# A change to a kernel

A Trainium2 kernel in raw Bass. Each change is traced through the code before it is run; then its result is given, and at the end why.

## The inputs

From the reference program:

~~~python
kernel_name = 'mk_sandwich_d1_jaxref_r4_667b44'
~~~

The reference program's inputs, by name, type and shape:

~~~text
L0_attn_x: float32 [2, 2048, 256]
L0_attn_Wq: float32 [1024, 256]
L0_attn_Wk: float32 [1024, 256]
L0_attn_Wv: float32 [1024, 256]
L0_attn_Wa: float32 [1024, 256]
L0_attn_ba: float32 [1024]
L0_attn_Wb: float32 [16, 256]
L0_attn_bb: float32 [16]
L0_attn_Wg: float32 [16, 256]
L0_attn_bg: float32 [16]
L0_attn_WaR: float32 [1024, 256]
L0_attn_baR: float32 [1024]
L0_attn_Wo: float32 [256, 1024]
L0_attn_ln_w: float32 [256]
L0_attn_ln_b: float32 [256]
L0_ffn_router_w: float32 [64, 256]
L0_ffn_e_bias: float32 [64]
L0_ffn_Wg: float32 [64, 256, 128]
L0_ffn_Wu: float32 [64, 256, 128]
L0_ffn_Wd: float32 [64, 128, 256]
L0_ffn_SWg: float32 [256, 256]
L0_ffn_SWu: float32 [256, 256]
L0_ffn_SWd: float32 [256, 256]
~~~

## The kernel

This version passes the check below. Parts that the changes do not touch are left out, as marked.

~~~python
# ... lines 1 to 4 stand in the diff
ALU = mybir.AluOpType
ACT = mybir.ActivationFunctionType
F32 = mybir.dt.float32
AX_X = mybir.AxisListType.X
P = 128
C = 64
NB = 6
NW = 2
# ... lines 13 to 16 left out
E = 64
# ... lines 18 to 21 left out
TILES = 320
TABLE = TILES * P + P
BLOCKS = 32
X_RING = 6
Y_RING = 3
ROW = 256 + 1
TAIL = 5600
PACK = 2 * 257 + 256
# ... lines 30 to 36 left out
def order_of_jobs(n, chunks):
    front, route = n + 1 < chunks, n >= 1
# ... lines 39 to 51 left out
class Order:
    def __init__(self, chunks):
        self.chunks = chunks
        self.engine, self.emptied, self.done, self.before = {}, {}, {}, {}
        self.place = {}
        for table, banks in ((SMALL, range(NB)), (WIDE, range(NB, NB + NW))):
            seen, user = collections.Counter(), {}
            signalled, ready = 0, collections.deque(banks)
            for n in range(-1, chunks):
                for kind, i in order_of_jobs(n, chunks):
# ... lines 62 to 70 left out
                    self.before[n, name] = user.get(bank)
                    self.emptied[n, name] = seen[table[kind]]
# ... lines 73 to 84 stand in the diff
    stored = sum(blank_before(m + 1) - blank_before(m) for m in range(n % 3, n + 1, 3))
    eng.wait_ge(t.sem[f"blank{n % 3}_stored"], 16 * stored)
def need(eng, t, name, value):
    if value > 0:
        eng.wait_ge(t.sem[name], value)
def wait_done(eng, t, o, n, name):
    eng.wait_ge(t.sem["front_mm" if o.engine[n, name][0] else "mm_done"], o.done[n, name])
def wait_emptied(eng, t, o, n, name):
    front, engine = o.engine[n, name]
    if engine == "out":
        eng.wait_ge(t.sem["out_emptied"], o.emptied[n, name])
    else:
        eng.wait_ge(t.sem["front_" + engine if front else engine + "_emptied"], o.emptied[n, name])
class Tensors:
    pass
def semaphores(nc, ctx, names):
    sems = {n: ctx.enter_context(nc.semaphore(n)) for n in names}
    return sems, [sems[n] for n in names]
def alloc_shared(nc, ctx):
    t = Tensors()
    def sb(name, shape, dtype=F32):
        return ctx.enter_context(nc.sbuf_tensor(name, shape, dtype))
    t.ident = sb("ident", [P, P])
    t.ps = [ctx.enter_context(nc.psum_tensor(f"bank{i}", [P, 512], F32)) for i in range(8)]
    names = ["consts_loaded", "x_loaded", "x_res_loaded",
             "mm_done", "front_mm", "dve_emptied", "act_emptied", "out_emptied", "front_dve", "front_act",
             "dve_link", "act_link", "ln_var_ready", "ln_guess_ready", "xhat_ready", "x2_made", "y_normed", "res_ready",
             "keys_squared", "norm_ready", "bg_exp_ready", "beta_ready", "key_ready",
             "coef_ready", "act_diag", "pool_diag", "restart_ready", "queries_made",
             "N_ready", "T_ready", "inv_s_ready", "inv_r_ready", "B_ready", "BR_ready", "PR_flipped", "PR_done", "O_flipped", "O_begun", "O_done",
             "scan_done", "log_ready", "dec_ready", "plus_made", "states_ready", "pool_link", "xf_ready",
# ... lines 116 to 123 stand in the diff
    t.sem, t.sems = semaphores(nc, ctx, names)
    return t
def alloc_tail(nc, ctx, t):
    def sb(name, shape, dtype=F32):
        return ctx.enter_context(nc.sbuf_tensor(name, shape, dtype))
# ... lines 129 to 132 left out
    take = carve(t.tail, TAIL)
# ... lines 134 to 137 left out
    t.shg, t.shu, t.shd = (take(512).rearrange("p (k n) -> p k n", n=256) for i in range(3))
    t.sh_sig, t.sh_h, t.sh_y = take(2 * P), take(2 * P), take(256)
    t.upper, t.ones_sq = take(P), take(P)
    t.rw = take(2 * E).rearrange("p (k n) -> p k n", n=E)
    (t.sel, t.sel_sum, t.place, t.score, t.sfc, t.work, t.page_at, t.room, t.page_top, t.total, t.rank, t.fresh,
     t.shift, pages0, pages1) = (take(E) for i in range(15))
    t.pages = [pages0, pages1]
    t.place8 = take(TOP)
    t.e_bias, t.top = take(E), take(E).rearrange("p (g n) -> p g n", n=8)
    t.gsum, t.gtop, t.grep, t.gmask = (take(8) for i in range(4))
    t.wsum = take(2)
# ... lines 149 to 159 stand in the diff
    t.bg_bias = sb("bg_bias", [P, 2, 16])
    t.lnw, t.lnb = sb("lnw", [P, 2]), sb("lnb", [P, 2])
    t.eye = sb("eye", [P, C])
# ... lines 163 to 182 stand in the diff
    t.pq = sb("pq", [P, 2, 16, C])
    t.rqplus = sb("rqplus", [P, 16, C])
    t.V, t.KRt = sb("V", [P, 16, C]), sb("KRt", [P, 16, C])
    t.bgz = sb("bgz", [P, 2, 16])
    t.beta = [sb(f"beta{i}", [P, 2, 16]) for i in range(2)]
    t.L = [sb("L_s", [P, 16, C]), sb("L_r", [P, 16, C])]
    t.T, t.N, t.Z = (sb(n, [P, 32, Q]) for n in ("T", "N", "Z"))
    t.D = t.T
    t.tri, t.step = sb("tri", [P, Q, Q]), sb("step", [P, 256])
    t.inv = [sb("inv_s", [P, 16, C]), sb("inv_r", [P, 16, C])]
    t.pqT = sb("pqT", [P, 16, 2, C])
    t.rqT = sb("rqT", [P, 16, C])
    t.kT = [sb("kT_s", [P, 16, C]), sb("kT_r", [P, 16, C])]
    t.B, t.U = sb("B", [P, 16, C]), sb("U", [P, 16, C])
    t.BR = sb("BR", [P, 16, C])
def alloc_weights(nc, ctx, t):
    t.more = ctx.enter_context(nc.sbuf_tensor("more", [P, 544], F32))
    t.tile_expert = ctx.enter_context(nc.sbuf_tensor("tile_expert", [1, 3 * P], I32))
    t.w = ctx.enter_context(nc.sbuf_tensor("w", [P, E, PACK], F32))
def alloc_experts(t):
    take = carve(t.tail, TAIL)
    t.x_slot = [take(ROW) for i in range(X_RING)]
    t.y_slot = [take(256) for i in range(Y_RING)]
    t.xT_slot, t.h_slot, t.hT_slot, t.sig_slot = ([take(n) for i in range(3)] for n in (2 * P, P, P, P + 1))
    t.term = [take(256) for i in range(4)]
    t.x2_row = take(256)
    take = carve(t.more, 544)
    t.total_row = [take(256) for i in range(2)]
    t.share, t.fin_stats, t.fin_mv, t.fin_tmp = take(8), take(6), take(2), take(2)
# ... lines 212 to 253 left out
    link(nc.vector.match_replace(out=t.grep[:], in_to_replace=t.gtop[:], in_values=t.gsum[:], imm_value=-BIG))
# ... lines 255 to 257 left out
def route_best(nc, t, link):
    link(nc.vector.max(t.gtop[:], t.sfc[:]))
    link(nc.vector.match_replace(out=t.work[:], in_to_replace=t.gtop[:], in_values=t.sfc[:], imm_value=-BIG))
    link(nc.vector.tensor_scalar(t.sel[:], t.work[:], -BIG, None, ALU.is_equal))
    nc.vector.tensor_tensor(t.sel_sum[:], t.sel_sum[:], t.sel[:], ALU.add).then_inc(t.sem["sel_ready"], 1)
def route_weights(nc, t, link, row):
    link(nc.vector.tensor_tensor(t.work[:], t.sel[:], t.score[:], ALU.mult))
# ... lines 265 to 274 stand in the diff
    link(nc.vector.scalar_tensor_tensor(out=t.shift[:], in0=after[:], scalar=float(P), in1=t.page_top[:],
                                        op0=ALU.mult, op1=ALU.subtract))
    nc.vector.tensor_tensor(t.rank[:], t.rank[:], t.page_at[:], ALU.add)
    link(nc.vector.tensor_tensor(t.place[:], t.place[:], t.shift[:], ALU.mult))
    nc.vector.tensor_tensor(t.shift[:], t.shift[:], t.fresh[:], ALU.mult)
    link(nc.vector.tensor_tensor(t.place[:], t.place[:], t.rank[:], ALU.add))
    nc.vector.scalar_tensor_tensor(out=t.room[:], in0=t.fresh[:], scalar=float(P), in1=t.room[:],
                                   op0=ALU.mult, op1=ALU.add)
    link(nc.vector.scalar_tensor_tensor(out=t.place[:], in0=t.place[:], scalar=1.0, in1=t.sel[:],
                                        op0=ALU.add, op1=ALU.mult))
    link(nc.vector.tensor_tensor(t.page_at[:], t.page_at[:], t.shift[:], ALU.add))
    nc.vector.scalar_tensor_tensor(out=t.page_top[:], in0=t.page_at[:], scalar=float(P), in1=t.room[:],
                                   op0=ALU.add, op1=ALU.add)
# ... lines 288 to 297 left out
def wait_scattered(eng, t, count, which=range(TOP)):
    for k in which:
        eng.wait_ge(t.sem[f"scattered{k}"], 16 * count)
# ... lines 301 to 316 left out
        mm = nc.tensor.matmul(ps[:, 0:256], t.sh_h[:, P * half:P * half + P], t.shd[:, half, :],
                              start=(half == 0), stop=(half == 1))
    return mm
def rank_matmuls(nc, t, ps):
    nc.tensor.matmul(ps[:, 0:E], t.upper[:, :], t.sel[:], start=True, stop=True)
    return nc.tensor.matmul(ps[:, E:2 * E], t.ones_sq[:, :], t.sel_sum[:], start=True, stop=True)
# ... lines 323 to 341 left out
        mm = nc.tensor.matmul(ps[:, 256 * m:256 * m + 256], t.ones_pair[:, :],
                              squares[:, 512 * i + 256 * m:512 * i + 256 * m + 256], start=True, stop=True)
    return mm
def key_norms(nc, t, link, sums):
    link(nc.scalar.activation(sums, sums, ACT.Ln, bias=t.tiny[:, 1:2]))
# ... lines 347 to 366 left out
def attention(nc, t, chunks, X, d):
    o = Order(chunks)
    with nc.Block() as block:
# ... lines 370 to 373 left out
        def _(sp):
            def blank_pages(n, begin, end):
                for i in range(begin, end):
                    sp.dma_start(d.table[P * i + 1:P * i + P + 1, :], t.blank[:, :]).then_inc(
                        t.sem[f"blank{n % 3}_stored"], 16)
            for n in range(chunks):
                front, route, ahead = flags(n)
                first = blank_before(n)
                blank_pages(n, first, (3 * first + blank_before(n + 1)) // 4)
                if ahead:
# ... lines 384 to 389 stand in the diff
                    sp.dma_start(t.x_res[C * b:C * b + C, :], X(n, b)).then_inc(t.sem["x_res_loaded"], 16)
                blank_pages(n, (3 * first + blank_before(n + 1)) // 4, (first + blank_before(n + 1)) // 2)
                sp.wait_ge(t.sem["N_ready"], n + 1)
                blank_pages(n, (first + blank_before(n + 1)) // 2, blank_before(n + 1))
                sp.wait_ge(t.sem["sh_ready"], n + 1)
                sp.dma_start(d.sh(n), t.sh_y[:, :]).then_inc(t.sem["sh_stored"], 16)
            sp.wait_ge(t.sem["x_loaded"], 32 * (chunks - 2))
            for n in range(chunks - 3, chunks):
# ... lines 398 to 403 stand in the diff
            def begin(n, name):
                if o.before[n, name]:
                    wait_emptied(pe, t, o, *o.before[n, name])
                return o.bank(t, n, name)
            def four(banks, unit, pairs, first=True, last=True, whole=False, rows=range(8), flip=0):
                for i in rows:
                    for m, (lhsT, rhs) in enumerate(pairs):
                        begin, end = m == 0, m == len(pairs) - 1
                        if whole:
                            begin, end = first and i == rows[0] and begin, last and i == rows[-1] and end
# ... lines 414 to 438 left out
                mm.then_inc(t.sem["front_mm"], 1)
# ... lines 440 to 457 left out
            for n in range(chunks):
                front, route, ahead = flags(n)
# ... lines 460 to 464 left out
                    mm.then_inc(t.sem["front_mm"], 1)
# ... lines 466 to 477 left out
                    gate_matmuls(nc, t, ps).then_inc(t.sem["front_mm"], 1)
# ... lines 479 to 497 left out
                mm.then_inc(t.sem["front_mm"], 1)
# ... lines 499 to 503 left out
                mm.then_inc(t.sem["front_mm"], 1)
# ... lines 505 to 512 left out
                        norm_matmul(nc, t, ps, i).then_inc(t.sem["front_mm"], 1)
                ps = begin(n, "SG")
                shared_up(nc, t, ps).then_inc(t.sem["front_mm"], 1)
# ... lines 516 to 545 left out
                wait_emptied(pe, t, o, n, "X0")
                pe.wait_ge(t.sem["inv_s_ready"], n + 1)
# ... lines 548 to 550 left out
                    ins.then_inc(t.sem["PR_done"], 1)
# ... lines 552 to 554 left out
                ps = begin(n, "SD")
                wait_emptied(pe, t, o, n, "SG")
                shared_down(nc, t, ps).then_inc(t.sem["front_mm"], 1)
                wait_emptied(pe, t, o, n, "X1")
# ... lines 559 to 572 stand in the diff
                for hp in range(8):
                    rows = t.V[:, at_out(hp):at_out(hp) + 2, :].rearrange("p b n -> p (b n)")
                    mm = nc.tensor.matmul(ps[:, 0:256], rows, t.wo[:, hp, :], start=(hp == 0), stop=(hp == 7))
                mm.then_inc(t.sem["mm_done"], 1)
                if front:
# ... lines 578 to 580 left out
        def _(dve):
            links = [0]
            def link(ins):
                links[0] += 1
                ins.then_inc(t.sem["dve_link"], 1)
                dve.wait_ge(t.sem["dve_link"], links[0])
            def mm(n, name):
                wait_done(dve, t, o, n, name)
                return o.bank(t, n, name)
# ... lines 590 to 592 left out
            def masked(n):
                dve.wait_ge(t.sem["coef_ready"], o.base("coef_ready", n + 1))
# ... lines 595 to 597 left out
                                            ALU.mult).then_inc(t.sem["dve_emptied"], 1)
            def running_sum(n, gate):
                dve.wait_ge(t.sem["log_ready"], 2 * n + gate + 1)
                nc.vector.tensor_tensor_scan(t.c[:, gate, :, :].rearrange("p u n -> p (u n)"), t.restart[:],
                                             t.z[:, gate, :], 0.0, ALU.mult, ALU.add).then_inc(t.sem["scan_done"], 1)
            masked(-1)
            for n in range(chunks):
                front, route, ahead = flags(n)
# ... lines 606 to 624 left out
                                            ALU.subtract).then_inc(t.sem["dve_emptied"], 1)
# ... lines 626 to 637 left out
                                            ALU.mult).then_inc(t.sem["dve_emptied"], 1)
# ... lines 639 to 642 left out
                                            ALU.mult).then_inc(t.sem["dve_emptied"], 1)
# ... lines 644 to 660 left out
                    dve.wait_ge(t.sem["PR_done"], 2 * n + h + 1)
                    ps = o.bank(t, n, f"PR{h}")
                    nc.vector.tensor_tensor(r, by_mixed(t.V, h), in_pairs(ps),
                                            ALU.subtract).then_inc(t.sem["dve_emptied"], 1)
# ... lines 665 to 669 left out
                if route:
                    dve.wait_ge(t.sem["sel_ready"], o.base("sel_ready", n + 1))
                    route_weights(nc, t, link, t.xrow[n % 2])
                dve.wait_ge(t.sem["O_begun"], n + 1)
                for h in range(2):
                    ps = mm(n, f"SU{h}")
                    nc.vector.tensor_tensor(by_pair(t.S, h), in_pairs(ps), by_pair(t.S, h),
                                            ALU.add).then_inc(t.sem["dve_emptied"], 1)
                if front:
# ... lines 679 to 681 left out
                    dve.wait_ge(t.sem["dec_ready"], 2 * n + 2)
# ... lines 683 to 685 left out
                    nc.vector.tensor_tensor(t.pq[:, 0, :, 1:C], t.k[:, :, 1:C], t.dec[:, 0, :, 0:C - 1], ALU.mult)
                    nc.vector.tensor_copy(t.pq[:, 0, :, 0:1], t.k[:, :, 0:1])
                for h in range(2):
                    ps = mm(n, f"RU{h}")
                    nc.vector.tensor_tensor(by_pair(t.R, h), in_pairs(ps), by_pair(t.R, h),
                                            ALU.add).then_inc(t.sem["dve_emptied"], 1)
                ps = mm(n, "OUT")
                dve.wait_ge(t.sem["x2_stored"], 16 * n + 16)
                nc.vector.tensor_tensor(t.y[:], ps[:, 0:256], t.res[n % 3][:], ALU.add).then_inc(t.sem["dve_emptied"], 1)
# ... lines 695 to 707 stand in the diff
                    route_record(nc, t, link, n)
                    count_pages(nc, t, n, link)
                wait_emptied(dve, t, o, n, "OUT")
        @block.scalar
        def _(act):
            links = [0]
            def link(ins):
                links[0] += 1
                ins.then_inc(t.sem["act_link"], 1)
                act.wait_ge(t.sem["act_link"], links[0])
            def mm(n, name):
                wait_done(act, t, o, n, name)
                return o.bank(t, n, name)
            def empty(n, name, dst):
                ps = mm(n, name)
                nc.scalar.copy(dst, blk(ps[:, :])).then_inc(t.sem["act_emptied"], 1)
            def front_copy(n, name, dst):
                ps = mm(n, name)
                nc.scalar.copy(dst, blk(ps[:, :])).then_inc(t.sem["front_act"], 1)
# ... lines 727 to 740 left out
            def exp_gate(n, gate):
                for i in range(2):
                    ps = mm(n, f"{'ar'[gate]}{i}")
                    for m in range(4):
                        hp = 4 * i + m
                        ins = nc.scalar.activation(t.z[:, gate, P * hp:P * hp + P], ps[:, P * m:P * m + P], ACT.Exp,
                                                   bias=t.neg_bias[:, gate, hp:hp + 1], scale=-1.0)
                    ins.then_inc(t.sem["front_act"], 1)
# ... lines 749 to 751 left out
            def decays(n, gate):
                act.wait_ge(t.sem["scan_done"], 2 * n + gate + 1)
                link(nc.scalar.activation(t.dec[:, gate, :, :], t.c[:, gate, :, :], ACT.Exp, scale=-1.0))
                nc.scalar.activation(t.c[:, gate, :, :], t.c[:, gate, :, :], ACT.Exp).then_inc(t.sem["dec_ready"], 1)
# ... lines 756 to 775 left out
            for n in range(chunks):
                front, route, ahead = flags(n)
                norms = o.base("ln_var_ready", n)
                need(act, t, "queries_made", o.base("queries_made", n))
                if front:
                    exp_gate(n, 0)
# ... lines 782 to 792 stand in the diff
                    nc.scalar.activation(t.beta[(n + 1) % 2][:], t.bgz[:], ACT.Exp, scale=-1.0).then_inc(t.sem["beta_ready"], 1)
                    log_gate(n, 0)
                if front:
# ... lines 796 to 798 left out
                    need(act, t, "plus_made", o.base("plus_made", n))
                    nc.scalar.activation(t.norms[:], t.k[:].rearrange("p u n -> p (u n)"),
                                         ACT.Square).then_inc(t.sem["keys_squared"], 1)
                ps = mm(n, "RT")
                nc.scalar.copy(t.xfs[:], ps[:, 0:2 * P].rearrange("p (k n) -> p k n", n=P)).then_inc(t.sem["front_act"], 1)
                if ahead:
                    layer_norm(1, norms + 4, t.xhat[:, :], t.res[(n + 2) % 3][:, :]).then_inc(t.sem["xhat_ready"], 1)
# ... lines 806 to 808 left out
                nc.scalar.activation(t.score[:], ps[:, 0:E], ACT.Exp, scale=-1.0).then_inc(t.sem["front_act"], 1)
# ... lines 810 to 812 left out
                if front:
                    front_copy(n, "q0", t.q[:, half[0], :])
                    front_copy(n, "q1", t.q[:, half[1], :])
                    for i in range(2):
                        ps = mm(n, f"NS{i}")
                        nc.scalar.activation(t.norms[:, 512 * i:512 * i + 512], ps[:, :], ACT.Relu,
                                             bias=t.tiny[:, 0:1]).then_inc(t.sem["front_act"], 1)
                    wait_emptied(act, t, o, n, "NS1")
                    key_norms(nc, t, link, t.norms[:])
                if n >= 1:
                    wait_emptied(act, t, o, n - 1, "SG")
                shared_hidden_on_scalar(nc, act, t, link, mm(n, "SG"))
                act.wait_ge(t.sem["N_ready"], n + 1)
# ... lines 826 to 853 stand in the diff
                nc.scalar.copy(t.sh_y[:], ps[:, 0:256]).then_inc(t.sem["front_act"], 1)
                wait_emptied(act, t, o, n, "SD")
                act.sem_inc(t.sem["sh_ready"], 1)
                for h in range(2):
                    empty(n, f"W{h}", t.B[:, half[h], :])
                for h in range(2):
                    act.wait_ge(t.sem["O_done"], 2 * n + h + 1)
                    nc.scalar.copy(t.V[:, half[h], :], blk(o.bank(t, n, f"O{h}")[:, :])).then_inc(t.sem["out_emptied"], 1)
# ... lines 862 to 871 left out
        def _(pool):
# ... lines 873 to 881 left out
            for n in range(chunks):
                front, route, ahead = flags(n)
# ... lines 884 to 916 left out
def first_front(nc, t, X, d, consts, late):
    with nc.Block() as block:
# ... lines 919 to 963 left out
                pool.wait_ge(t.sem["dec_ready"], g + 1)
# ... lines 965 to 974 left out
            def link(ins):
                links[0] += 1
                ins.then_inc(t.sem["dve_link"], 1)
                dve.wait_ge(t.sem["dve_link"], links[0])
# ... lines 979 to 982 left out
                    dve.wait_ge(t.sem["front_mm"], 1)
# ... lines 984 to 997 left out
                    dve.wait_ge(t.sem["front_mm"], 1 + 2 * gate + i + 1)
# ... lines 999 to 1001 left out
                        bc(t.gate_bias[:, gate, 4 * i:4 * i + 4], P), ALU.add).then_inc(t.sem["front_dve"], 1)
# ... lines 1003 to 1007 left out
            dve.wait_ge(t.sem["front_mm"], 10)
# ... lines 1009 to 1014 left out
            dve.wait_ge(t.sem["dec_ready"], 2)
# ... lines 1016 to 1022 left out
            mm.then_inc(t.sem["front_mm"], 1)
# ... lines 1024 to 1031 left out
                    mm.then_inc(t.sem["front_mm"], 1)
# ... lines 1033 to 1038 left out
                mm.then_inc(t.sem["front_mm"], 1)
            pe.wait_ge(t.sem["late_loaded"], 16 * len(late))
            pe.wait_ge(t.sem["front_dve"], 4)
            gate_matmuls(nc, t, t.ps[2]).then_inc(t.sem["front_mm"], 1)
            pe.wait_ge(t.sem["keys_squared"], 1)
            for i in range(2):
                norm_matmul(nc, t, t.ps[i], i).then_inc(t.sem["front_mm"], 1)
        @block.scalar
        def _(act):
            links = [0]
            def link(ins):
                links[0] += 1
                ins.then_inc(t.sem["act_link"], 1)
                act.wait_ge(t.sem["act_link"], links[0])
# ... lines 1053 to 1062 left out
            act.wait_ge(t.sem["front_mm"], 1)
# ... lines 1064 to 1068 left out
            for gate in range(2):
                act.wait_ge(t.sem["front_dve"], 2 * gate + 2)
                link(nc.scalar.activation(t.z[:, gate, :], t.z[:, gate, :], ACT.Exp, scale=-1.0))
                nc.scalar.activation(t.z[:, gate, :], t.z[:, gate, :], ACT.Ln, bias=1.0).then_inc(t.sem["log_ready"], 1)
            for h in range(2):
                act.wait_ge(t.sem["front_mm"], 5 + h + 1)
                ins = nc.scalar.copy(t.k[:, half[h], :], blk(t.ps[4 + h][:, :]))
            ins.then_inc(t.sem["front_act"], 1)
            for h in range(2):
                act.wait_ge(t.sem["front_mm"], 7 + h + 1)
                ins = nc.scalar.copy(t.q[:, half[h], :], blk(t.ps[6 + h][:, :]))
            ins.then_inc(t.sem["front_act"], 1)
            for gate in range(2):
                act.wait_ge(t.sem["scan_done"], gate + 1)
                link(nc.scalar.activation(t.dec[:, gate, :, :], t.c[:, gate, :, :], ACT.Exp, scale=-1.0))
                nc.scalar.activation(t.c[:, gate, :, :], t.c[:, gate, :, :], ACT.Exp).then_inc(t.sem["dec_ready"], 1)
            act.wait_ge(t.sem["front_mm"], 10)
            gate_exp(nc, t, t.ps[2]).then_inc(t.sem["bg_exp_ready"], 1)
            act.wait_ge(t.sem["tiny_ready"], 1)
            sums = t.norms[:]
            for i in range(2):
                act.wait_ge(t.sem["front_mm"], 11 + i)
# ... lines 1091 to 1093 left out
def last_tile(nc, t, d, chunks):
    before, row = t.xrow[(chunks - 1) % 2], t.xrow[chunks % 2]
# ... lines 1096 to 1103 stand in the diff
            def link(ins):
                links[0] += 1
                ins.then_inc(t.sem["dve_link"], 1)
                dve.wait_ge(t.sem["dve_link"], links[0])
# ... lines 1108 to 1114 left out
            nc.vector.tensor_tensor(t.y[:], t.x_res[:], t.y[:], ALU.add).then_inc(t.sem["x2_made"], 1)
# ... lines 1116 to 1120 left out
            route_best(nc, t, link)
            dve.wait_ge(t.sem["sel_ready"], 1)
# ... lines 1123 to 1129 stand in the diff
            link(nc.vector.tensor_copy(t.order_i[:], t.page_order[:]))
            nc.vector.tensor_scalar(t.tab_i[:], t.order_i[:], E - 1, None, ALU.bitwise_and).then_inc(t.sem["tab_ready"], 1)
# ... lines 1132 to 1134 left out
        def _(act):
            links = [0]
            def link(ins):
                links[0] += 1
                ins.then_inc(t.sem["act_link"], 1)
                act.wait_ge(t.sem["act_link"], links[0])
# ... lines 1141 to 1147 left out
            nc.scalar.dma_start(d.x2(chunks), t.y[:, :]).then_inc(t.sem["x2_stored"], 16)
            act.wait_ge(t.sem["front_mm"], 1)
            nc.scalar.copy(t.xfs[:], t.ps[0][:, 0:2 * P].rearrange("p (k n) -> p k n", n=P)).then_inc(
                t.sem["front_act"], 1)
            act.wait_ge(t.sem["front_mm"], 2)
            nc.scalar.activation(t.score[:], t.ps[1][:, 0:E], ACT.Exp, scale=-1.0).then_inc(t.sem["front_act"], 1)
            act.wait_ge(t.sem["front_mm"], 3)
# ... lines 1155 to 1159 left out
            act.wait_ge(t.sem["front_mm"], 5)
# ... lines 1161 to 1168 left out
        def _(pe):
# ... lines 1170 to 1172 left out
            mm.then_inc(t.sem["front_mm"], 1)
# ... lines 1174 to 1176 left out
            mm.then_inc(t.sem["front_mm"], 1)
            shared_up(nc, t, t.ps[3]).then_inc(t.sem["front_mm"], 1)
            pe.wait_ge(t.sem["sel_ready"], 1)
            rank_matmuls(nc, t, t.ps[2]).then_inc(t.sem["front_mm"], 1)
            pe.wait_ge(t.sem["sh_h_ready"], 1)
            shared_down(nc, t, t.ps[5]).then_inc(t.sem["front_mm"], 1)
# ... lines 1183 to 1191 left out
def experts(nc, t, d, out):
    T_bank, gu_bank, hT_bank, y_bank = (0, 1), (2, 3, 4), 5, (6, 7)
    last = TILES + 20
# ... lines 1195 to 1199 left out
    with nc.Block() as block:
        @block.sync
        def _(sp):
# ... lines 1203 to 1209 stand in the diff
                if 0 <= i < TILES:
                    sp.wait_ge(t.sem["y_ready"], i + 1)
                    sp.dma_start(d.y_table[P * i + 1:P * i + P + 1, :], t.y_slot[i % Y_RING]).then_inc(
                        t.sem[f"y_stored{i % Y_RING}"], 16)
                b = block_at(s, 24)
                if b is not None:
                    sp.wait_ge(t.sem["fin_done"], b + 1)
                    for s2 in range(2):
                        sp.dma_start(out[s2, C * b:C * b + C, :], t.total_row[b % 2][C * s2:C * s2 + C, :]).then_inc(
                            t.sem[f"out_stored{b % 2}"], 16)
                b = block_at(s, 10)
                if b is not None:
                    if b >= 2:
                        sp.wait_ge(t.sem[f"out_stored{b % 2}"], 32 * (b // 2))
                    sp.dma_start(t.total_row[b % 2], d.sh(b + 1)).then_inc(t.sem[f"sh_loaded{b % 2}"], 16)
                b = block_at(s, 16)
                if b is not None:
                    need(sp, t, "fin_done", b)
                    sp.dma_start(t.x2_row, d.x2(b + 1)).then_inc(t.sem["x2_loaded"], 16)
            for j in range(2):
                sp.wait_ge(t.sem[f"out_stored{j}"], 32 * (BLOCKS // 2))
        @block.gpsimd
        def _(pool):
            for b in range(BLOCKS):
                for j in range(Y_RING):
                    pool.wait_ge(t.sem[f"y_stored{j}"], 16 * len(range(j, closed(b) + 1, Y_RING)))
                for p in range(TOP // 2):
                    m = TOP // 2 * b + p
                    if m >= 2:
                        pool.wait_ge(t.sem["pair_added"], m - 1)
# ... lines 1240 to 1246 left out
        def _(pe):
            expert = {}
            def transpose(i):
                pe.wait_ge(t.sem[f"row_loaded{i % X_RING}"], 16 * (i // X_RING + 1))
                if i >= 2:
                    pe.wait_ge(t.sem["xT_ready"], i - 1)
# ... lines 1253 to 1255 left out
                mm.then_inc(t.sem["xT_done"], 1)
            def weights(i, begin, n):
                return t.w[:, bass.ds(expert[i], 1), begin:begin + n].rearrange("p o k -> p (o k)")
            def gate_up(i):
                expert[i] = pe.value_load(t.tile_expert[0:1, i:i + 1], min_val=0, max_val=E - 1)
                pe.wait_ge(t.sem["xT_ready"], i + 1)
                if i >= 3:
                    pe.wait_ge(t.sem["h_ready"], i - 2)
# ... lines 1264 to 1267 left out
                mm.then_inc(t.sem["gu_done"], 1)
            def turn(i):
                pe.wait_ge(t.sem["h_ready"], i + 1)
                if i >= 1:
                    pe.wait_ge(t.sem["hT_ready"], i)
                nc.tensor.transpose(t.ps[hT_bank][:, 0:P], t.h_slot[i % 3][:, :], t.ident[:, :]).then_inc(
                    t.sem["hT_done"], 1)
            def down(i):
                pe.wait_ge(t.sem["hT_ready"], i + 1)
                if i >= 2:
                    pe.wait_ge(t.sem["y_ready"], i - 1)
                nc.tensor.matmul(t.ps[y_bank[i % 2]][:, 0:256], t.hT_slot[i % 3][:, :], weights(i, 514, 256),
                                 start=True, stop=True).then_inc(t.sem["y_done"], 1)
            for s in range(TILES + 5):
# ... lines 1282 to 1288 stand in the diff
                    down(s - 5)
                if 4 <= s <= TILES + 3:
                    turn(s - 4)
        @block.scalar
        def _(act):
            links = [0]
            def link(ins):
                links[0] += 1
                ins.then_inc(t.sem["sig_link"], 1)
                act.wait_ge(t.sem["sig_link"], links[0])
            def copy_x(i):
                act.wait_ge(t.sem["xT_done"], i + 1)
                if i >= 3:
                    act.wait_ge(t.sem["gu_done"], i - 2)
                nc.scalar.copy(t.xT_slot[i % 3][:, :], t.ps[T_bank[i % 2]][:, 0:256]).then_inc(t.sem["xT_ready"], 1)
            def sigmoid(i):
                act.wait_ge(t.sem["gu_done"], i + 1)
                if i >= 3:
                    act.wait_ge(t.sem["h_ready"], i - 2)
                sig = t.sig_slot[i % 3]
                link(nc.scalar.activation(sig, t.ps[gu_bank[i % 3]][:, 0:P + 1], ACT.Exp, scale=-1.0))
                link(nc.scalar.activation(sig, sig, ACT.Ln, bias=1.0))
                nc.scalar.activation(sig, sig, ACT.Exp, scale=-1.0).then_inc(t.sem["sig_ready"], 1)
            def copy_h(i):
                act.wait_ge(t.sem["hT_done"], i + 1)
                if i >= 3:
                    act.wait_ge(t.sem["y_done"], i - 2)
                nc.scalar.copy(t.hT_slot[i % 3][:, :], t.ps[hT_bank][:, 0:P]).then_inc(t.sem["hT_ready"], 1)
# ... lines 1317 to 1332 left out
        def _(dve):
            links = [0]
            def link(ins):
                links[0] += 1
                ins.then_inc(t.sem["fin_link"], 1)
# ... lines 1338 to 1351 stand in the diff
                    dve.wait_ge(t.sem[f"y_stored{i % Y_RING}"], 16 * (i // Y_RING))
                nc.vector.tensor_scalar(t.y_slot[i % Y_RING], t.ps[y_bank[i % 2]][:, 0:256],
                                        t.share[:, i % 8:i % 8 + 1], None, ALU.mult).then_inc(t.sem["y_ready"], 1)
            def add_pair(b, p):
                m = TOP // 2 * b + p
                term, other, total = t.term[2 * (m % 2)], t.term[2 * (m % 2) + 1], t.total_row[b % 2]
                dve.wait_ge(t.sem[f"gathered{m % 2}"], 32 * (m // 2 + 1))
                link(nc.vector.tensor_tensor(term, term, other, ALU.add))
                if p == 0:
                    dve.wait_ge(t.sem[f"sh_loaded{b % 2}"], 16 * (b // 2 + 1))
                nc.vector.tensor_tensor(total, total, term, ALU.add).then_inc(t.sem["pair_added"], 1)
                dve.wait_ge(t.sem["pair_added"], m + 1)
# ... lines 1364 to 1366 left out
            def output(b):
                total = t.total_row[b % 2]
                dve.wait_ge(t.sem["fin_guess"], b + 1)
                dve.wait_ge(t.sem["fin_var"], b + 1)
# ... lines 1371 to 1377 stand in the diff
                    weigh(s - 3)
                b = block_at(s, 17)
# ... lines 1380 to 1388 left out
def clear(nc, sems):
    nc.gpsimd.dma_reset(range(sems[0].num, sems[-1].num + 1))
    nc.gpsimd.sem_clear(range(sems[0].num, sems[-1].num + 1))
    nc.all_engine_barrier()
def carve(tensor, size):
    at = [0]
    def take(n):
        begin, at[0] = at[0], at[0] + (n + 7) // 8 * 8
        assert begin + n <= size
        return tensor[:, begin:begin + n]
    return take
class Dram:
    pass
def program(nc, a, out):
    chunks = a["x"].shape[1] // C
    Xv = a["x"].rearrange("b (n t) d -> n b t d", t=C)
    d = Dram()
    d.x2_rows, d.sh_rows = (nc.dram_tensor(n, ((chunks + 1) * P, 256), F32, kind="Internal").ap() for n in ("x2_rows", "sh_rows"))
    d.table, d.y_table = (nc.dram_tensor(n, (TABLE, k), F32, kind="Internal").ap() for n, k in (("table", ROW), ("y_table", 256)))
    d.tab = nc.dram_tensor("tile_table", (1, 3 * P), I32, kind="Internal").ap()
    d.wpack, d.zeros = a["wpack"], a["blank"]
    d.x2, d.sh = (lambda n, rows=rows: rows[P * n:P * n + P, :] for rows in (d.x2_rows, d.sh_rows))
    def X(n, b):
        return Xv[n, b]
# ... lines 1413 to 1433 stand in the diff
        clear(nc, t.sems)
def layouts(np, d):
# ... lines 1436 to 1441 left out
    a["wq"], a["wk"], a["wa"], a["war"] = (kt(f("L0_attn_" + n)) for n in ("Wq", "Wk", "Wa", "WaR"))
    wv = kt(f("L0_attn_Wv")).reshape(P, 2, 8, 2, C)
    a["wv"] = wv.transpose(0, 1, 3, 2, 4).reshape(P, 2, 2, 512)
    wo = f("L0_attn_Wo").T.reshape(2, 2, 2, P, 256)
    wo = np.stack([wo[:, 0], np.roll(wo[:, 1], C, axis=2)], axis=1).reshape(8, P, 256)
# ... lines 1447 to 1460 left out
    rw = f("L0_ffn_router_w").reshape(E, 2, P, 1)
# ... lines 1462 to 1467 left out
    a["tile_of"] = tiles.astype(np.float32)
# ... lines 1469 to 1491 left out
~~~

## The check

Each version is built for the chip and then run in the instruction-level simulator with its race detector on. The run must end, and the outputs must be finite and agree with the reference within bounds. A version can fail by a data race, a semaphore race, a deadlock, NaN or inf, wrong values, a read of memory that it has not written, or a refusal by the build. The simulator fills memory that was never written with NaN and refuses most reads of bytes that still belong to an earlier tile. The race detector takes semaphore waits and drains, with what follows from them, as order. Queue order serves between TensorE's matmuls and transposes, except in the row-tile case below; on another engine it does not order a compute instruction's write after an earlier compute instruction's read, whatever the distance. It also counts as data races, when nothing orders them, two engines on one PSUM bank and 32-partition quadrant, reads included; two matmuls from different row tiles of one tiling mode into one bank and quadrant; and two Pool instructions in which different Q7 cores both read or both write the same 16 partitions, the cores being counted from each operand's start partition. A wait on an engine's compute instruction covers its earlier compute instructions. Most reads of SBUF or PSUM bytes last written under another tensor's name are refused, padding included.

## Change 1, to the kernel above

~~~diff
--- before.py
+++ after.py
@@ -1,4 +1,5 @@
 import collections
+import math
 from contextlib import ExitStack
 import concourse.bass as bass
 from concourse import mybir
@@ -73,12 +74,17 @@
                     self.place[n, name], user[bank] = bank, (n, name)
                     if kind not in HELD:
                         ready.append(bank)
+        for n in range(chunks):
+            self.emptied[n, "Z1"], self.emptied[n, "X0"] = self.emptied[n, "X0"], self.emptied[n, "Z1"]
     def bank(self, t, n, name):
         return t.ps[self.place[n, name]]
     def base(self, name, n):
         front, routed, ahead = min(n, self.chunks - 1), max(n - 1, 0), min(n, self.chunks - 2)
         return {"res_ready": ahead, "xhat_ready": ahead, "ln_var_ready": 2 * n + 2 * ahead, "plus_made": front,
                 "queries_made": front, "coef_ready": 4 * front, "sel_ready": routed}[name]
+EARLY = [(0, 4), (4, 8), (8, 12), (12, 16), (16, 18), (62, 64)]
+def load_experts(eng, t, d, begin, end, sem):
+    eng.dma_start(t.w[:, begin:end, :], d.wpack[begin:end].rearrange("e p k -> p e k")).then_inc(t.sem[sem], 16)
 def blank_before(n):
     return min(40 * n, TILES) if n < 2 else min(64 + 8 * n, TILES)
 def wait_blank(eng, t, n):
@@ -116,8 +122,8 @@
              "x2_stored", "sh_stored", "sh_ready", "sel_ready", "rec_ready",
              "late_loaded", "zeros_stored", "tiny_ready",
              "sh_sig_ready", "sh_h_ready", "tab_stored", "tab_loaded", "tab_ready", "blank0_stored", "blank1_stored", "blank2_stored",
-             "w_loaded", "xT_done", "gu_done", "hT_done", "y_done", "xT_ready", "sig_ready", "h_ready", "hT_ready", "y_ready",
-             "sig_link", "h_link", "y_stored0", "y_stored1", "y_stored2", "gathered0", "gathered1", "pair_added",
+             "w_loaded", "w_early", "xT_done", "gu_done", "hT_done", "y_done", "xT_ready", "sig_ready", "h_ready", "hT_ready", "y_ready",
+             "share_taken", "sig_link", "h_link", "y_stored0", "y_stored1", "y_stored2", "gathered0", "gathered1", "pair_added",
              "sh_loaded0", "sh_loaded1", "x2_loaded", "fin_link", "fin_var", "fin_guess", "fin_done", "out_stored0", "out_stored1"]
     names += [f"scattered{k}" for k in range(TOP)]
     names += [f"row_loaded{i}" for i in range(X_RING)]
@@ -149,11 +155,20 @@
     t.page_seen = take(3 * E).rearrange("p (k n) -> p k n", n=E)
     t.page_hit = take(3 * E).rearrange("p (k n) -> p k n", n=E)
     t.tile_of, t.page_order = take(3), take(3)
-def alloc_attention(nc, ctx, t):
+def alloc_attention(t):
+    take = carve(t.w[:, :, :].rearrange("p e k -> p (e k)"), E * PACK)
     def sb(name, shape):
-        return ctx.enter_context(nc.sbuf_tensor(name, shape, F32))
+        ap = take(math.prod(shape[1:]))
+        if len(shape) == 3:
+            return ap.rearrange("p (a b) -> p a b", b=shape[2])
+        if len(shape) == 4:
+            return ap.rearrange("p (a b c) -> p a b c", b=shape[2], c=shape[3])
+        return ap
     t.wq, t.wk, t.wa, t.war = (sb(n, [P, 2, 1024]) for n in ("wq", "wk", "wa", "war"))
     t.wv = sb("wv", [P, 2, 2, 512])
+    t.z = sb("z", [P, 2, 1024])
+    t.k, t.q = sb("k", [P, 16, C]), sb("q", [P, 16, C])
+    t.norms = sb("norms", [P, 1024])
     t.wo = sb("wo", [P, 8, 256])
     t.wbg = sb("wbg", [P, 2, 2, 16])
     t.gate_bias = sb("gate_bias", [P, 2, 8])
@@ -163,20 +178,17 @@
     t.neg_strict = sb("neg_strict", [P, C])
     t.neg_bias = sb("neg_bias", [P, 2, 8])
     t.pq_mask = sb("pq_mask", [P, 2, C])
-    t.restart = ctx.enter_context(nc.sbuf_tensor("restart", [P, 1024], mybir.dt.bfloat16))
+    t.restart = sb("restart", [P, 512]).bitcast(mybir.dt.bfloat16)
     t.ones_pair = sb("ones_pair", [P, P])
-    t.norms = sb("norms", [P, 1024])
     t.blank = sb("blank", [P, ROW])
     t.S, t.R = sb("S", [P, 16, C]), sb("R", [P, 16, C])
     t.x_new = sb("x_new", [P, 256])
     t.res = [sb(f"res{i}", [P, 256]) for i in range(3)]
     t.xhat = sb("xhat", [P, 256])
     t.xnT = sb("xnT", [P, 2, P])
-    t.z = sb("z", [P, 2, 1024])
     t.c = sb("c", [P, 2, 16, C])
     t.dec = t.z[:].rearrange("p g (u n) -> p g u n", n=C)
     t.dec_end = [sb(f"dec_end{i}", [P, 2, 16]) for i in range(2)]
-    t.k, t.q = sb("k", [P, 16, C]), sb("q", [P, 16, C])
     t.kplus_both = sb("kplus", [P, 2, 1024])
     t.kplus = [t.kplus_both[:, g, :].rearrange("p (u n) -> p u n", n=C) for g in range(2)]
     t.kminus = [t.c[:, 0, :, :], t.c[:, 1, :, :]]
@@ -265,10 +277,11 @@
     link(nc.vector.tensor_reduce(t.wsum[:, 0:1], t.work[:], AX_X, ALU.add))
     link(nc.vector.tensor_scalar(t.wsum[:, 1:2], t.wsum[:, 0:1], 1e-20, 1.0 / SCALE, ALU.add, ALU.mult))
     link(nc.vector.reciprocal(row[:, 256:257], t.wsum[:, 1:2]))
-def route_pages(nc, t, link, ps, n):
+def route_ranks(nc, t, link, ps):
+    link(nc.vector.tensor_copy(t.total[:], ps[:, E:2 * E]))
+    return nc.vector.tensor_tensor(t.rank[:], ps[:, 0:E], t.total[:], ALU.add)
+def route_pages(nc, t, link, n):
     before, after = t.pages[(n + 1) % 2], t.pages[n % 2]
-    link(nc.vector.tensor_copy(t.total[:], ps[:, E:2 * E]))
-    nc.vector.tensor_tensor(t.rank[:], ps[:, 0:E], t.total[:], ALU.add)
     link(nc.vector.tensor_tensor(t.fresh[:], t.total[:], t.room[:], ALU.is_gt))
     link(nc.vector.tensor_tensor_scan(after[:], t.ones_sq[:, 0:E], t.fresh[:], before[:, E - 1:E], ALU.mult, ALU.add))
     nc.vector.tensor_tensor(t.place[:], t.rank[:], t.room[:], ALU.is_ge)
@@ -384,6 +397,11 @@
                     need(sp, t, "res_ready", o.base("res_ready", n))
                     for b in range(2):
                         sp.dma_start(t.x_new[C * b:C * b + C, :], X(n + 2, b)).then_inc(t.sem["x_loaded"], 16)
+                if n == chunks - 1:
+                    wait_done(sp, t, o, n - 1, "V1")
+                    sp.wait_ge(t.sem["queries_made"], o.base("queries_made", n))
+                    for begin, end in EARLY:
+                        load_experts(sp, t, d, begin, end, "w_early")
                 sp.wait_ge(t.sem["x2_made"], n + 1)
                 sp.dma_start(d.x2(n), t.y[:, :]).then_inc(t.sem["x2_stored"], 16)
                 for b in range(2):
@@ -398,6 +416,7 @@
                 wait_blank(sp, t, n)
             sp.wait_ge(t.sem["x_res_loaded"], 32 * chunks)
             sp.wait_ge(t.sem["x2_stored"], 16 * chunks)
+            sp.wait_ge(t.sem["w_early"], 16 * len(EARLY))
             sp.wait_ge(t.sem["sh_stored"], 16 * chunks)
         @block.tensor
         def _(pe):
@@ -559,14 +578,14 @@
                 pe.wait_ge(t.sem["inv_r_ready"], n + 1)
                 pe.wait_ge(t.sem["BR_ready"], 2 * n + 2)
                 crossed(n, "W", mixed, [(of(t.inv[1]), of(t.BR))])
+                if route:
+                    ps = begin(n, "RK")
+                    pe.wait_ge(t.sem["sel_ready"], o.base("sel_ready", n + 1))
+                    rank_matmuls(nc, t, ps).then_inc(t.sem["front_mm"], 1)
                 wait_emptied(pe, t, o, n, "W1")
                 for ins in four(O, out_unit, [(of(t.B, at_mixed), of(t.rqT, at_pair))], first=False, whole=True):
                     ins.then_inc(t.sem["O_done"], 1)
                 crossed(n, "RU", pair, [(of(t.kT[1], at_pair), of(t.B, at_mixed))])
-                if route:
-                    ps = begin(n, "RK")
-                    pe.wait_ge(t.sem["sel_ready"], o.base("sel_ready", n + 1))
-                    rank_matmuls(nc, t, ps).then_inc(t.sem["front_mm"], 1)
                 ps = begin(n, "OUT")
                 for h in range(2):
                     wait_emptied(pe, t, o, n, f"O{h}")
@@ -695,13 +714,12 @@
                 if front:
                     wait_emptied(dve, t, o, n, "q1")
                     nc.vector.tensor_tensor(t.pq[:, 1, :, :], t.q[:], t.dec[:, 0, :, :], ALU.mult)
-                    nc.vector.tensor_tensor(t.rqplus[:], t.q[:], t.dec[:, 1, :, :], ALU.mult)
-                    nc.vector.tensor_copy(t.dec_end[(n + 1) % 2][:], t.dec[:, :, :, C - 1]).then_inc(t.sem["queries_made"], 1)
+                    nc.vector.tensor_tensor(t.rqplus[:], t.q[:], t.dec[:, 1, :, :], ALU.mult).then_inc(t.sem["queries_made"], 1)
                 if front:
                     masked(n)
                 if route:
-                    route_pages(nc, t, link, mm(n, "RK"), n)
-                    dve.sem_inc(t.sem["front_dve"], 1)
+                    route_ranks(nc, t, link, mm(n, "RK")).then_inc(t.sem["front_dve"], 1)
+                    route_pages(nc, t, link, n)
                 if route:
                     if n >= 2:
                         wait_scattered(dve, t, n - 1)
@@ -782,11 +800,12 @@
                 layer_norm(2, norms + 1, t.y[:, :], t.y[:, :]).then_inc(t.sem["y_normed"], 1)
                 for h in range(2):
                     empty(n, f"KR{h}", even_odd(t.KRt, h))
+                if front:
+                    exp_gate(n, 1)
                 layer_norm(3, norms + 2, t.xrow[n % 2][:, 0:256], t.y[:, :]).then_inc(t.sem["xf_ready"], 1)
                 if ahead:
                     layer_norm(0, norms + 3, t.res[(n + 2) % 3][:, :], t.x_new[:, :]).then_inc(t.sem["res_ready"], 1)
                 if front:
-                    exp_gate(n, 1)
                     gate_exp(nc, t, mm(n, "BG")).then_inc(t.sem["front_act"], 1)
                     wait_emptied(act, t, o, n, "BG")
                     link(nc.scalar.activation(t.bgz[:], t.bgz[:], ACT.Ln, bias=1.0))
@@ -826,28 +845,32 @@
                 def inverse_diagonal(q):
                     r = slice(Q * q, Q * q + Q)
                     return nc.scalar.copy(t.inv[0][r, :, Q * (q % 2):Q * (q % 2) + Q], t.N[r, 0:16, :])
-                inverse_diagonal(0)
-                inverse_diagonal(1)
-                for g in range(2):
+                def first_product(g):
                     ps = mm(n, f"Z{g}")
                     for j in range(2):
                         r = slice(C * j, C * j + Q)
                         ins = nc.scalar.copy(t.Z[r, 16 * g:16 * g + 16, :], ps[r, :].rearrange("p (u n) -> p u n", n=Q))
                     ins.then_inc(t.sem["act_emptied"], 1)
-                inverse_diagonal(2)
-                inverse_diagonal(3).then_inc(t.sem["inv_s_ready"], 1)
                 def lower_block(g):
                     ps = mm(n, f"X{g}")
                     for j in range(2):
                         r = slice(C * j, C * j + Q)
                         ins = nc.scalar.copy(t.inv[g][r, :, Q:2 * Q], ps[r, :].rearrange("p (u n) -> p u n", n=Q))
                     ins.then_inc(t.sem["act_emptied"], 1)
+                inverse_diagonal(0)
+                inverse_diagonal(1)
+                first_product(0)
+                inverse_diagonal(2)
+                inverse_diagonal(3).then_inc(t.sem["inv_s_ready"], 1)
                 lower_block(0)
+                first_product(1)
                 for h in range(2):
                     empty(n, f"U{h}", t.U[:, half[h], :])
                 if front:
                     decays(n, 0)
                     decays(n, 1)
+                    act.wait_ge(t.sem["dec_ready"], 2 * n + 2)
+                    link(nc.scalar.copy(t.dec_end[(n + 1) % 2][:], t.dec[:, :, :, C - 1]))
                 lower_block(1)
                 ps = mm(n, "SD")
                 need(act, t, "sh_stored", 16 * n)
@@ -1096,8 +1119,8 @@
     with nc.Block() as block:
         @block.sync
         def _(sp):
-            for e in range(0, E, 4):
-                sp.dma_start(t.w[:, e:e + 4, :], d.wpack[e:e + 4].rearrange("e p k -> p e k")).then_inc(t.sem["w_loaded"], 16)
+            for e in range(18, 62, 4):
+                load_experts(sp, t, d, e, e + 4, "w_loaded")
         @block.vector
         def _(dve):
             links = [0]
@@ -1123,7 +1146,8 @@
             route_weights(nc, t, link, row)
             dve.wait_ge(t.sem["front_mm"], 4)
             wait_scattered(dve, t, 1)
-            route_pages(nc, t, link, t.ps[2], chunks)
+            route_ranks(nc, t, link, t.ps[2])
+            route_pages(nc, t, link, chunks)
             route_record(nc, t, link, chunks)
             link(count_pages(nc, t, chunks, link))
             link(nc.vector.tensor_reduce(t.page_order[:], t.page_seen[:], AX_X, ALU.add))
@@ -1203,7 +1227,8 @@
             for s in range(last + 8):
                 if s < TILES:
                     if s >= X_RING:
-                        sp.wait_ge(t.sem["h_ready"], s - X_RING + 1)
+                        sp.wait_ge(t.sem["xT_done"], s - X_RING + 1)
+                        sp.wait_ge(t.sem["share_taken"], s - X_RING + 1)
                     sp.dma_start(t.x_slot[s % X_RING], d.table[P * s + 1:P * s + P + 1, :]).then_inc(
                         t.sem[f"row_loaded{s % X_RING}"], 16)
                 i = s - 9
@@ -1282,7 +1307,7 @@
                 if s < TILES:
                     transpose(s)
                 if s == 2:
-                    pe.wait_ge(t.sem["w_loaded"], 16 * (E // 4))
+                    pe.wait_ge(t.sem["w_loaded"], 16 * 11)
                 if 2 <= s <= TILES + 1:
                     gate_up(s - 2)
                 if s >= 5:
@@ -1338,14 +1363,18 @@
                 dve.wait_ge(t.sem["fin_link"], links[0])
             def hidden(i):
                 dve.wait_ge(t.sem["sig_ready"], i + 1)
-                dve.wait_ge(t.sem[f"row_loaded{i % X_RING}"], 16 * (i // X_RING + 1))
-                x, sig, h, ps = t.x_slot[i % X_RING], t.sig_slot[i % 3], t.h_slot[i % 3], t.ps[gu_bank[i % 3]]
-                nc.vector.tensor_tensor(t.share[:, i % 8:i % 8 + 1], sig[:, 0:1], x[:, 256:257], ALU.mult)
+                dve.wait_ge(t.sem["share_taken"], i + 1)
+                sig, h, ps = t.sig_slot[i % 3], t.h_slot[i % 3], t.ps[gu_bank[i % 3]]
+                nc.vector.tensor_tensor(t.share[:, i % 8:i % 8 + 1], sig[:, 0:1], t.share[:, i % 8:i % 8 + 1], ALU.mult)
                 if i >= 3:
                     dve.wait_ge(t.sem["hT_done"], i - 2)
                 nc.vector.tensor_tensor(h[:, :], ps[:, 1:P + 1], sig[:, 1:P + 1], ALU.mult).then_inc(t.sem["h_link"], 1)
                 dve.wait_ge(t.sem["h_link"], i + 1)
                 nc.vector.tensor_tensor(h[:, :], ps[:, P + 1:2 * P + 1], h[:, :], ALU.mult).then_inc(t.sem["h_ready"], 1)
+            def take_share(i):
+                dve.wait_ge(t.sem[f"row_loaded{i % X_RING}"], 16 * (i // X_RING + 1))
+                nc.vector.tensor_copy(t.share[:, i % 8:i % 8 + 1], t.x_slot[i % X_RING][:, 256:257]).then_inc(
+                    t.sem["share_taken"], 1)
             def weigh(i):
                 dve.wait_ge(t.sem["y_done"], i + 1)
                 if i >= Y_RING:
@@ -1371,7 +1400,11 @@
                 link(nc.vector.tensor_scalar(total, total, t.fin_mv[:, 0:1], t.fin_tmp[:, 1:2], ALU.subtract, ALU.mult))
                 dve.wait_ge(t.sem["x2_loaded"], 16 * (b + 1))
                 nc.vector.tensor_tensor(total, total, t.x2_row, ALU.add).then_inc(t.sem["fin_done"], 1)
+            for i in range(3):
+                take_share(i)
             for s in range(last):
+                if s + 3 < TILES:
+                    take_share(s + 3)
                 if s < TILES:
                     hidden(s)
                 if 3 <= s <= TILES + 2:
@@ -1413,21 +1446,20 @@
     with ExitStack() as whole:
         t = alloc_shared(nc, whole)
         alloc_tail(nc, whole, t)
-        with ExitStack() as ctx:
-            alloc_attention(nc, ctx, t)
-            consts = [(t.lnw[:], a["lnw"]), (t.lnb[:], a["lnb"]), (t.ident[:], a["ident"]), (t.wa[:], a["wa"]),
-                      (t.gate_bias[:], a["gate_bias"]), (t.war[:], a["war"]), (t.wk[:], a["wk"]), (t.wq[:], a["wq"]),
-                      (t.bg_bias[:], a["bg_bias"])]
-            late = [(t.wv[:], a["wv"]), (t.wo[:], a["wo"]), (t.wbg[:], a["wbg"]),
-                    (t.eye[:], a["eye"]), (t.neg_strict[:], a["neg_strict"]), (t.ones_pair[:], a["ones_pair"]),
-                    (t.pq_mask[:], a["pq_mask"]), (t.rw[:], a["rw"]), (t.e_bias[:], a["e_bias"]), (t.shg[:], a["shg"]),
-                    (t.shu[:], a["shu"]), (t.shd[:], a["shd"]), (t.upper[:], a["upper"]),
-                    (t.blank[:], a["blank"]), (t.tile_of[:], a["tile_of"])]
-            first_front(nc, t, X, d, consts, late)
-            clear(nc, t.sems)
-            attention(nc, t, chunks, X, d)
-            clear(nc, t.sems)
         alloc_weights(nc, whole, t)
+        alloc_attention(t)
+        consts = [(t.lnw[:], a["lnw"]), (t.lnb[:], a["lnb"]), (t.ident[:], a["ident"]), (t.wa[:], a["wa"]),
+                  (t.gate_bias[:], a["gate_bias"]), (t.war[:], a["war"]), (t.wk[:], a["wk"]), (t.wq[:], a["wq"]),
+                  (t.bg_bias[:], a["bg_bias"])]
+        late = [(t.wv[:], a["wv"]), (t.wo[:], a["wo"]), (t.wbg[:], a["wbg"]),
+                (t.eye[:], a["eye"]), (t.neg_strict[:], a["neg_strict"]), (t.ones_pair[:], a["ones_pair"]),
+                (t.pq_mask[:], a["pq_mask"]), (t.rw[:], a["rw"]), (t.e_bias[:], a["e_bias"]), (t.shg[:], a["shg"]),
+                (t.shu[:], a["shu"]), (t.shd[:], a["shd"]), (t.upper[:], a["upper"]),
+                (t.blank[:], a["blank"]), (t.tile_of[:], a["tile_of"])]
+        first_front(nc, t, X, d, consts, late)
+        clear(nc, t.sems)
+        attention(nc, t, chunks, X, d)
+        clear(nc, t.sems)
         alloc_experts(t)
         last_tile(nc, t, d, chunks)
         experts(nc, t, d, out)
~~~

### Trace

1. The hunks in order.
 - `math` import.
 - `Order`: swaps `emptied` of `Z1` and `X0`.
 - `EARLY` and `load_experts`: DMA of experts into `t.w`.
 - Names `w_early`, `share_taken`.
 - `alloc_attention`: every attention tensor becomes a slice of `t.w`; z, k, q, norms move forward; `restart` becomes a bitcast.
 - `route_ranks` split from `route_pages`.
 - SP in `attention`: six early loads at the last chunk, plus a final wait.
 - PE: `RK` moved before `O_done`.
 - DVE: `dec_end` copy removed, `front_dve` now on the rank instruction.
 - ACT: `exp_gate(n, 1)` earlier, order Z0, X0, Z1, `dec_end` copy added.
 - `last_tile`: loads experts 18 to 61 only, and calls `route_ranks`.
 - Experts: x_slot wait, `w_loaded` at 16 * 11, `take_share`.
 - `program`: `alloc_weights` first.

2. SBUF space. `t.w` is 64 * 770 * 4 = 197120 bytes. Tail 22400, ident 512, more 2176, tile_expert 1536: the sum is 223744. These already lived together once the attention context had closed, and the attention tensors now add nothing. Closed for the printed names.

3. Does the carve fit in E * PACK = 49280 floats? Q first: `ps[r, :].rearrange("p (u n) -> p u n", n=Q)` goes into 16 units from a 512-wide bank, so Q = 32. Running offsets:
 - wq, wk, wa, war 8192; wv 10240; z 12288; k, q 14336; norms 15360; wo 17408.
 - wbg 17472; gate_bias 17488; bg_bias 17520; lnw, lnb (8 each) 17536; eye 17600; neg_strict 17664; neg_bias 17680; pq_mask 17808; restart 18320; ones_pair 18448; blank (264) 18712.
 - S, R 20760; x_new 21016; res 21784; xhat 22040; xnT 22296; c 24344; dec_end 24408; kplus 26456.
 - pq 28504; rqplus 29528; V, KRt 31576; bgz 31608; beta 31672; L 33720; T, N, Z 36792; tri 37816; step 38072; inv 40120; pqT 42168; rqT 43192; kT 45240; B, U 47288; BR 48312.
 48312 is at most 49280, so the assert in `carve` holds. No printed line of `alloc_attention` is missing from this list.

4. Which floats do the early loads write? `(0, 4)` to `(16, 18)` cover 0 to 18 * 770 = 13860: wq, wk, wa, war, wv, z, k and the first 548 floats of q. `(62, 64)` covers 62 * 770 = 47740 to 49280. Is that tail free? BR occupies 47288 to 48312 by step 3. The intersection is 47740 to 48312, which is 572 floats per partition: part of unit 7 and units 8 to 15 of `t.BR`. Expert 63 begins at 48510, beyond BR, so expert 62 alone causes the overlap.

5. Is BR dead by the time of the load? SP issues it at `if n == chunks - 1:` after `wait_done(sp, t, o, n - 1, "V1")` and `queries_made >= base(n)`, with base = min(n, chunks - 1) = chunks - 1. That value is reached by the DVE instruction near the end of iteration chunks - 2, after `mm(n, "OUT")`. So chunk n - 1's BR reads in `W` are finished. In the last chunk PE still runs, outside any `if front`, `pe.wait_ge(t.sem["BR_ready"], 2 * n + 2)` and `crossed(n, "W", mixed, [(of(t.inv[1]), of(t.BR))])`. BR is therefore live in the last chunk, after the load has been issued.

6. Does something order the load with that use? `w_early` is a new name, and the diff waits for it once, at SP's end: `sp.wait_ge(t.sem["w_early"], 16 * len(EARLY))`. PE waits on `BR_ready`, `W` bank state and `inv_r_ready`, none of which the DMA increments. SP's next steps wait on `x2_made`, then issue more DMAs; the Trainium skill says DMAs complete only when their semaphore has its full count, so issue on SP proves nothing about landing. The BR producer stands in left-out lines, but unchanged lines cannot wait on a new semaphore. The DMA write of expert 62 and the PE read of BR in the last chunk are unordered. If the DMA lands later, `W` reads weights; if it lands earlier, the BR write destroys expert 62. A data race on every schedule.

7. The low loads: z, k, q. `queries_made` follows DVE's reads of dec and q. ACT's `dec_end` copy at chunk n - 1 precedes its `V` copies with `out_emptied`, and PE waits for those before `OUT`, on which DVE waits. ACT's read of z is covered. Pool's readers of k and dec stand in left-out lines and are not judged. wq to war are unread when `front` is false; wv is covered by `V1` done.

8. Swap of `emptied`. ACT now empties Z0, X0, Z1, X1, and the counts of `Z1` and `X0` exchange accordingly, both on `act_emptied`. `before` stores names, so lookups see the new counts. Whether PE waits for Z1 before issuing X0 stands in left-out lines; no cycle is shown by the printed ones.

9. `RK` earlier. Front jobs between the old and new places: none, so `front_mm` order is kept. `sel_ready` is waited by DVE before `SU0`, so it does not depend on O_done. RK's bank predecessor is in left-out lines. `route_ranks` puts `front_dve` on the last PSUM read of RK; `fresh` is then linked, and that wait covers the rank write before `place` reads it.

10. `take_share`. Column (s + 3) % 8 was last used by tile s - 5, read by `weigh(s - 5)` in step s - 2. `hidden(s - 1)` then waits on its own `h_link`, an instruction after that read; the wait covers earlier DVE work. The x_slot refill waits on `xT_done` and `share_taken`, its two readers. In `hidden`, `share_taken >= i + 1` covers the copy. Closed.

11. Loads in `last_tile`: range(18, 62, 4) gives 11 DMAs, 16 * 11 matches, and with `EARLY` all 64 experts are loaded. `w_early` is waited before `clear`. The names match too, since the slices belong to `w` itself.

12. Ranking. The certain fault is step 6: early load `(62, 64)` overwrites floats 47740 to 48312 of `t.BR` while the last chunk still produces and reads it. The race detector meets this during `attention`, before experts could yield wrong numbers. The open left-out points of steps 7 to 9 stand behind it. The forecast is a data race.

Verdict before the run: it fails with a data race (chance of passing: 5 in 100).

### Result

The version failed with a data race.

~~~text
RaceCondition: Single-core race (core 0)
WRITE(w) without proper synchronization with prior op WRITE(w) that updates w_early to 96, but this WRITE only waited on w_early >= 0. The prior op is SDMA packets on HWDGE queue of SP (qSPDynamicHW) engines 0,1,2,3,4,5,6,7,8,9,10,11,12,13,14,15 (#531 on engine 0).
Prior Instruction I-989 :  SP DMACopy out=[dt.float32@w_set+47740:[[49280, 128], [770, 2], [1, 770]]] in=[dt.float32@in_wpack_dram_set+6110720:[[770, 128], [98560, 2], [1, 770]]] queue=qSPDynamicHW mode=Copy oob_is_err=True cce_op=AluOpType.bypass single_packet=False ant_dge_precooked=True  update:S[w_early]+=16
Current Instruction I-39423 : DVE TensorTensor wait:S[PR_done]>=63 out=[dt.float32@w_set+47288:[[49280, 128], [256, 4], [192, 2], [1, 64]]] in=[dt.float32@w_set+29528:[[49280, 128], [256, 4], [192, 2], [1, 64]], dt.float32@bank4_set:[[512, 128], [1, 512]]] op=AluOpType.subtract  update:S[dve_emptied]++1
~~~

## Trying a fix

Steps 4 to 6 found this fault. I-989 writes `w_set+47740`, the `(62, 64)` load; I-39423 is the DVE write of `t.BR` from 47288, with `PR_done` 63 = 2 * 31 + 0 + 1, the last chunk. Expert 62 must load after attention, because floats from 48312 alone are spare; expert 63 can stay early.

~~~diff
--- before.py
+++ after.py
@@ -83,5 +83,5 @@
         return {"res_ready": ahead, "xhat_ready": ahead, "ln_var_ready": 2 * n + 2 * ahead, "plus_made": front,
                 "queries_made": front, "coef_ready": 4 * front, "sel_ready": routed}[name]
-EARLY = [(0, 4), (4, 8), (8, 12), (12, 16), (16, 18), (62, 64)]
+EARLY = [(0, 4), (4, 8), (8, 12), (12, 16), (16, 18), (63, 64)]
 def load_experts(eng, t, d, begin, end, sem):
     eng.dma_start(t.w[:, begin:end, :], d.wpack[begin:end].rearrange("e p k -> p e k")).then_inc(t.sem[sem], 16)
@@ -1120,6 +1120,6 @@
         @block.sync
         def _(sp):
-            for e in range(18, 62, 4):
-                load_experts(sp, t, d, e, e + 4, "w_loaded")
+            for e in range(18, 63, 5):
+                load_experts(sp, t, d, e, e + 5, "w_loaded")
         @block.vector
         def _(dve):
@@ -1308,5 +1308,5 @@
                     transpose(s)
                 if s == 2:
-                    pe.wait_ge(t.sem["w_loaded"], 16 * 11)
+                    pe.wait_ge(t.sem["w_loaded"], 16 * 9)
                 if 2 <= s <= TILES + 1:
                     gate_up(s - 2)
~~~

Expert 63 begins at 63 * 770 = 48510, past the carve's end at 48312, so the early tail load meets no attention tensor. The late loads cover 18 to 62 in nine DMAs of five experts, and the PE wait becomes 16 * 9. `len(EARLY)` stays six. The risks are a low-range reader in left-out lines of the last chunk, and the expert stage, which the failed run never reached; its printed waits look sound. Chance of passing: 83 in 100.

The patched version passed the check.

The run confirms that the two ranges no longer meet and that nine loads match `16 * 9`; the patched version was not run on a chip. The patch cures the fault and gives up expert 62's early load. "Expert 62 must load after attention" is too strong: it could load in the last chunk behind a wait for that chunk's `W` matmuls, the last readers of BR in the printed lines; that was not run. The regrouping of the late loads was not tested alone.

## Why change 1 failed

The rule is in the check: a DMA's access and a compute instruction's access of the same bytes, at least one of them a write, need an order between them that waits or drains give, directly or by what follows from them. The Trainium skill's DMA page agrees that completion is known only from the full semaphore count. Here that count is waited for only by SP, at the end of the block.

In the earlier passing kernel BR was its own tensor, and the experts loaded in `last_tile`, after `clear`.

A chip could be harmed too, though not run: a load landing first leaves expert 62 overwritten by BR, and one landing between BR's write and the `W` matmuls corrupts BR.

The trace in hindsight. The forecast was right. Steps 4 to 6 decided it: the overlap and the missing wait on `w_early` recount correctly.

Step 6 is partly false in "The BR producer stands in left-out lines": the `ALU.subtract` and its `PR_done` wait are printed; the binding of `r` and the later writes of BR, up to the one that raises `BR_ready`, are not, and the message's address shows that this instruction writes BR. "If the DMA lands later, `W` reads weights" is also false for a load landing after `W` has read.

Steps 7, 8 and 9 rested partly on left-out lines: Pool's readers, PE's wait for Z1 and RK's bank. The patched version keeps those changes and passes, which settles them in the simulator, along with the space sum of step 2.

To carry over. When live tensors are carved out of a buffer that an early DMA starts to fill, compute each tensor's float range against each load's range, and for every overlap find the last use of the tensor and a wait or drain that puts the load after it.
